# A change to a kernel

A Trainium2 kernel in Tile. Each change is traced through the code before it is run; then its result is given, and at the end why.

## The reference

~~~python
import numpy as np
import jax
import jax.numpy as jnp
def _softmax(x, axis=-1):
    return jax.nn.softmax(x, axis=axis)
def _gelu(x):
    return jax.nn.gelu(x, approximate=True)
def _silu(x):
    return jax.nn.silu(x)
def _sigmoid(x):
    return jax.nn.sigmoid(x)
def _layernorm(x, axis=-1, eps=1e-05):
    m = jnp.mean(x, axis=axis, keepdims=True)
    v = jnp.var(x, axis=axis, keepdims=True)
    return (x - m) / jnp.sqrt(v + eps)
def _scatter_add(tgt, idx, src, axis=0):
    return tgt.at[idx].add(src)
def _segment_sum(src, seg, n):
    return jax.ops.segment_sum(src, seg, n)
kernel_name = 'mk_recurrent_d1_jaxref_r4_bd9711'
def setup_inputs(seed: int=0):
    np.random.seed(seed)
    _w = jnp.asarray
    def _L0_attn_setup():
        import jax, jax.numpy as jnp
        import numpy as np
        BH = 32
        BW = 32
        key = jax.random.key(seed)
        k1, k2, k3, k4 = jax.random.split(key, 4)
        B, S, K, N = (2, 512, 1024, 1024)
        data = jax.random.normal(k1, (B, S, K), dtype=jnp.float32)
        weight = jax.random.normal(k2, (N, K), dtype=jnp.float32) * 0.02
        bias = jax.random.normal(k3, (N,), dtype=jnp.float32) * 0.02
        Nb, Kb = (N // BH, K // BW)
        block_on = jax.random.uniform(k4, (Nb, Kb)) < 0.3
        mask = jnp.repeat(jnp.repeat(block_on, BH, axis=0), BW, axis=1).astype(jnp.int32)
        return {'data': data, 'mask': mask, 'weight': weight, 'bias': bias}
    _L0_attn_in = _L0_attn_setup()
    def _L0_ffn_setup():
        import jax, jax.numpy as jnp
        import numpy as np
        import math
        B, S, IN, OUT = (4, 512, 1024, 1024)
        E, R, K = (8, 64, 128)
        SCALE = 64.0 / 64.0
        MULTIPLIER = 1.0
        key = jax.random.key(seed)
        ks = jax.random.split(key, 6)
        return {'x': jax.random.normal(ks[0], (B, S, IN), jnp.float32), 'W_org': jax.random.normal(ks[1], (OUT, IN), jnp.float32) * 0.02, 'lora_down': jax.random.normal(ks[2], (E, IN, R), jnp.float32) * 0.02, 'lora_up': jax.random.normal(ks[3], (E, R, OUT), jnp.float32) * 0.02, 'lora_keys': jax.random.normal(ks[4], (E, K), jnp.float32), 'Wq': jax.random.normal(ks[5], (K, IN), jnp.float32) * 0.02}
    _L0_ffn_in = _L0_ffn_setup()
    _d = {'L0_attn_data': _L0_attn_in['data'], 'L0_attn_mask': _L0_attn_in['mask'], 'L0_attn_weight': _L0_attn_in['weight'], 'L0_attn_bias': _L0_attn_in['bias'], 'L0_ffn_W_org': _L0_ffn_in['W_org'], 'L0_ffn_lora_down': _L0_ffn_in['lora_down'], 'L0_ffn_lora_up': _L0_ffn_in['lora_up'], 'L0_ffn_lora_keys': _L0_ffn_in['lora_keys'], 'L0_ffn_Wq': _L0_ffn_in['Wq']}
    _x0 = _d['L0_attn_data']
    _d['L0_attn_data'] = jax.random.normal(jax.random.fold_in(jax.random.key(seed), 1), (2, 1024, 1024), dtype=_x0.dtype)
    del _x0
    return _d
def reference(L0_attn_data, L0_attn_mask, L0_attn_weight, L0_attn_bias, L0_ffn_W_org, L0_ffn_lora_down, L0_ffn_lora_up, L0_ffn_lora_keys, L0_ffn_Wq):
    def _L0_attn_ref(data, mask, weight, bias):
        import jax, jax.numpy as jnp
        import numpy as np
        BH = 32
        BW = 32
        N, K = weight.shape
        Nb, Kb = (N // BH, K // BW)
        bm = mask.reshape(Nb, BH, Kb, BW).sum(axis=(1, 3)) > 0
        wb = weight.reshape(Nb, BH, Kb, BW) * bm[:, None, :, None].astype(weight.dtype)
        w = wb.reshape(N, K)
        out = jnp.einsum('bsk,nk->bsn', data, w) + bias
        return out
    def _L0_ffn_ref(x, W_org, lora_down, lora_up, lora_keys, Wq):
        import jax, jax.numpy as jnp
        import numpy as np
        import math
        B, S, IN, OUT = (4, 512, 1024, 1024)
        E, R, K = (8, 64, 128)
        SCALE = 64.0 / 64.0
        MULTIPLIER = 1.0
        base = jnp.einsum('bsi,oi->bso', x, W_org)
        q = jnp.einsum('bi,ki->bk', x.mean(axis=1), Wq)
        scores = jnp.einsum('bk,ek->be', q, lora_keys) / math.sqrt(K)
        coeffs = jax.nn.softmax(scores, axis=-1)
        h = jnp.einsum('bsi,eir->bser', x, lora_down)
        delta = jnp.einsum('be,bser,ero->bso', coeffs, h, lora_up)
        return base + delta * (SCALE * MULTIPLIER)
    x = L0_attn_data
    xn = _layernorm(x, axis=-1)
    s = _L0_attn_ref(xn, L0_attn_mask, L0_attn_weight, L0_attn_bias)
    g = _silu(_L0_ffn_ref(xn, L0_ffn_W_org, L0_ffn_lora_down, L0_ffn_lora_up, L0_ffn_lora_keys, L0_ffn_Wq))
    x = x + s * g
    return x
_drawn_inputs = setup_inputs
def setup_inputs(seed=0):
    import zlib
    import numpy as np
    out = dict(_drawn_inputs(seed))
    spreads = {}
    factors = {'L0_attn_bias': 8.0,
     'L0_ffn_lora_down': 8.0,
     'L0_ffn_lora_up': 8.0,
     'L0_ffn_lora_keys': 8.0,
     'L0_ffn_Wq': 8.0}
    for name, (base, spread) in spreads.items():
        noise = np.random.default_rng([zlib.crc32(name.encode()), seed]).standard_normal(out[name].shape)
        drawn = base * np.exp(spread * noise) if base else spread * noise
        out[name] = jnp.asarray(drawn.astype(out[name].dtype))
    for name, factor in factors.items():
        out[name] = (out[name] * factor).astype(out[name].dtype)
    return out
~~~

## The kernel

This version passes the check below.

~~~python
import math
from contextlib import ExitStack
import concourse.bass as bass
import concourse.tile as tile
from concourse import mybir
from concourse._compat import with_exitstack
from concourse.masks import make_identity
F32 = mybir.dt.float32
F32R = mybir.dt.float32r
BF16 = mybir.dt.bfloat16
I32 = mybir.dt.int32
AF = mybir.ActivationFunctionType
ALU = mybir.AluOpType
AX = mybir.AxisListType
P = 128
B = 2
S = 1024
D = 1024
NKT = D // P
NH = 512
NQ = 256
TPB = S // P
E_, R_, KQ = 8, 64, 128
EPS = 1e-5
NWARM = 13
NWARM2 = 8
@with_exitstack
def kernel_body(
    ctx: ExitStack,
    tc: tile.TileContext,
    x: bass.AP,
    xT: bass.AP,
    mask: bass.AP,
    wT: bass.AP,
    bias: bass.AP,
    worgT: bass.AP,
    down: bass.AP,
    up: bass.AP,
    keysT: bass.AP,
    wq: bass.AP,
    out: bass.AP,
):
    nc = tc.nc
    cpool = ctx.enter_context(tc.tile_pool(name="const", bufs=1))
    wpool = ctx.enter_context(tc.tile_pool(name="wslot", bufs=2))
    xpool = ctx.enter_context(tc.tile_pool(name="xg", bufs=2))
    cupool = ctx.enter_context(tc.tile_pool(name="cu", bufs=1))
    stash_p = ctx.enter_context(tc.tile_pool(name="stash", bufs=8))
    nat = ctx.enter_context(tc.tile_pool(name="nat", bufs=3))
    stage = ctx.enter_context(tc.tile_pool(name="stage", bufs=2))
    small = ctx.enter_context(tc.tile_pool(name="small", bufs=2))
    ps_acc = ctx.enter_context(tc.tile_pool(name="ps_acc", bufs=4, space=bass.MemoryType.PSUM))
    ps_w = ctx.enter_context(tc.tile_pool(name="ps_w", bufs=2, space=bass.MemoryType.PSUM))
    ps_s = ctx.enter_context(tc.tile_pool(name="ps_s", bufs=2, space=bass.MemoryType.PSUM))
    ident = cpool.tile([P, P], F32, name="ident")
    make_identity(nc, ident)
    ones_r = cpool.tile([P, P], F32R, name="ones_r")
    nc.vector.memset(ones_r.bitcast(F32), 1.0)
    inv_s = cpool.tile([P, P], F32R, name="inv_s")
    nc.vector.memset(inv_s.bitcast(F32), 1.0 / S)
    mhalf = cpool.tile([P, 1], F32, name="mhalf")
    nc.vector.memset(mhalf, -0.5)
    ebase = cpool.tile([P, E_], F32, name="ebase")
    nc.vector.memset(ebase, math.e)
    expand = cpool.tile([P, NKT * P], BF16, name="expand")
    nc.vector.memset(expand, 1.0)
    ex4 = expand.rearrange("p (kb i) -> p kb i", i=32)
    nc.gpsimd.affine_select(
        out=ex4, in_=ex4, compare_op=ALU.is_ge, fill=0.0, base=0,
        pattern=[[-4, 32], [0, 32]], channel_multiplier=1,
    )
    nc.gpsimd.affine_select(
        out=ex4, in_=ex4, compare_op=ALU.is_ge, fill=0.0, base=3,
        pattern=[[4, 32], [0, 32]], channel_multiplier=-1,
    )
    pick4 = cpool.tile([P, 4], F32, name="pick4")
    nc.vector.tensor_reduce(pick4, ident.rearrange("p (a j) -> p j a", j=4), AX.X, ALU.add)
    keys_sb = cpool.tile([P, E_], F32, name="keys_sb")
    bias_bc = cpool.tile([P, D], F32, name="bias_bc")
    wq_sb = cpool.tile([P, D], F32, name="wq_sb")
    m_sb = cpool.tile([P, NKT, 32], F32, name="m_sb")
    rstd = cpool.tile([P, B * TPB], F32, name="rstd")
    acc = [cpool.tile([P, D], F32, name=f"acc{b}", tag="acc") for b in range(B)]
    xg = {}
    negm = {}
    stat = {}
    def bn(t, xn, h):
        if t not in stat:
            stat[t] = small.tile([P, 2, 6], F32, name="st", bufs=4)
        nc.vector.bn_stats(stat[t][:, h, :], xn[:, h * NH : (h + 1) * NH])
    def rstd_of(t):
        mv = small.tile([P, 2], F32, name="mv", bufs=10)
        nc.vector.bn_aggr(mv, stat[t])
        ve = small.tile([P, 1], F32, name="ve", bufs=3)
        nc.vector.tensor_scalar(ve, mv[:, 1:2], EPS, None, ALU.add)
        nc.gpsimd.tensor_tensor(rstd[:, t : t + 1], ve, mhalf, ALU.pow)
        negm[t] = mv[:, 0:1]
    def shift_of(t):
        mr = small.tile([P, 1], F32, name="mr", bufs=3)
        nc.vector.tensor_scalar(mr, negm[t], rstd[:, t : t + 1], -1.0, ALU.mult, ALU.mult)
        stat[t] = mr
    def norm(t, src, dst):
        nc.scalar.activation(dst, src, AF.Identity, bias=stat[t], scale=rstd[:, t : t + 1])
    natural = {}
    def nat_stats(b, i):
        t = b * TPB + i
        xn = nat.tile([P, D], F32, name="xnat", tag="nat")
        nc.sync.dma_start(xn, x[t * P : (t + 1) * P, :])
        bn(t, xn, 0)
        bn(t, xn, 1)
        rstd_of(t)
        natural[t] = xn
    def nat_norm(b, i):
        t = b * TPB + i
        xn = natural[t]
        shift_of(t)
        norm(t, xn, acc[b] if i == 0 else xn)
    def nat_add(b, i):
        if i > 0:
            nc.vector.tensor_tensor(acc[b], acc[b], natural.pop(b * TPB + i), ALU.add)
    def group(b, g):
        if (b, g) not in xg:
            xg[(b, g)] = xpool.tile([P, NKT, 2, NH], F32R, name="xgrp", tag="xg")
        return xg[(b, g)]
    turned = {}
    def turn(key, src_cols):
        pool, tag = ((ps_s, "ps_s"), (ps_w, "psw"))[len(turned) % 2]
        pt = pool.tile([P, 4, P], F32, name="pt", tag=tag)
        for k in range(4):
            nc.tensor.transpose(pt[:, k, :], src_cols(k), ident)
        turned[key] = pt
    mean_ps = {}
    staged = {}
    def spread_means(b, g):
        dh = stage.tile([P, 4, P], F32R, name="dh", tag="st", bufs=6)
        dl = stage.tile([P, 4, P], F32R, name="dl", tag="st", bufs=6)
        for j in range(4):
            m = negm[b * TPB + 4 * g + j]
            nc.vector.tensor_scalar(dh[:, j, :], ident, m, None, ALU.mult)
            nc.vector.scalar_tensor_tensor(
                dl[:, j, :], ident, m, dh[:, j, :].bitcast(F32), ALU.mult, ALU.subtract
            )
        ps = ps_s.tile([P, NH], F32, name="mean_ps", tag="ps_s")
        nc.tensor.matmul(ps, lhsT=ones_r, rhs=dh.rearrange("p j t -> p (j t)"), start=True, stop=False)
        nc.tensor.matmul(ps, lhsT=ones_r, rhs=dl.rearrange("p j t -> p (j t)"), start=False, stop=True)
        mean_ps[(b, g)] = ps
    def xprep(b, g, kt):
        dst = group(b, g)
        t0 = b * S + g * NH
        st = stage.tile([P, NH], F32, name="xt", tag="st", bufs=6)
        nc.sync.dma_start(st, xT[kt * P : (kt + 1) * P, t0 : t0 + NH])
        nc.vector.tensor_tensor(st, st, mean_ps[(b, g)], ALU.subtract)
        nc.scalar.copy(dst[:, kt, 0, :], st)
        staged[("x", g, kt)] = st
    def xprep_lo(b, g, kt):
        st = staged.pop(("x", g, kt))
        dst = group(b, g)
        nc.vector.tensor_tensor(dst[:, kt, 1, :], st, dst[:, kt, 0, :].bitcast(F32), ALU.subtract)
    def xpreps(b, g, kts):
        for kt in kts:
            xprep(b, g, kt)
        for kt in kts:
            xprep_lo(b, g, kt)
    msum = {}
    spread = {}
    def mask_sum(qr, c, mt, eng, part=0):
        if qr not in msum:
            msum[qr] = small.tile([P, 2, 2], F32, name="s2")
        o = msum[qr][:, part, c : c + 1]
        if eng is nc.scalar:
            nc.scalar.activation(mt.bitcast(F32), mt, AF.Copy, accum_out=o)
        else:
            nc.vector.tensor_reduce(o, mt, AX.X, ALU.add)
    def mask_join(qr):
        m = msum[qr]
        nc.vector.tensor_tensor(m[:, 0, 1:2], m[:, 0, 1:2], m[:, 1, 1:2], ALU.add)
    def mask_spread(qr):
        r4 = small.tile([P, 2, 4], BF16, name="r4")
        nc.vector.scalar_tensor_tensor(
            r4, msum[qr][:, 0, :].unsqueeze(2).to_broadcast([P, 2, 4]), 0.0,
            pick4.unsqueeze(1).to_broadcast([P, 2, 4]), ALU.is_gt, ALU.mult,
        )
        spread[qr] = r4
    def mask_apply_mm(qr):
        r4 = spread[qr]
        mp = ps_s.tile([P, NKT, 8], F32, name="mp", tag="ps_s")
        for kt in range(NKT):
            nc.tensor.matmul(
                mp[:, kt, :], lhsT=expand[:, kt * P : (kt + 1) * P],
                rhs=r4.rearrange("p a b -> p (a b)"), start=True, stop=True,
            )
        spread[qr] = mp
    def mask_apply_cp(qr):
        nc.vector.tensor_copy(m_sb[:, :, 8 * qr : 8 * (qr + 1)], spread[qr])
    def mask_part(qr, c):
        mt = nat.tile([P, D], I32, name="mt", tag="nat")
        nc.sync.dma_start(mt, mask[2 * qr + c])
        mask_sum(qr, c, mt, nc.vector)
        if c == 1:
            mask_spread(qr)
            mask_apply_mm(qr)
            mask_apply_cp(qr)
    def new_slot():
        return wpool.tile([P, NKT, 2, NH], F32R, name="slot", tag="w")
    def s_mul(dst, h, kt):
        st = stage.tile([P, NH], F32, name="ws", tag="st", bufs=6)
        nc.sync.dma_start(st, wT[kt * P : (kt + 1) * P, h * NH : (h + 1) * NH])
        v = st.rearrange("p (b i) -> p b i", i=32)
        nc.vector.tensor_tensor(
            v, v, m_sb[:, kt, 16 * h : 16 * (h + 1)].unsqueeze(2).to_broadcast([P, 16, 32]), ALU.mult
        )
        nc.scalar.copy(dst[:, kt, 0, :], st)
        staged[("s", h, kt)] = st
    def s_lo(dst, h, kt):
        st = staged.pop(("s", h, kt))
        nc.vector.tensor_tensor(dst[:, kt, 1, :], st, dst[:, kt, 0, :].bitcast(F32), ALU.subtract)
    csel = {}
    def coeffs(b):
        def halves():
            hi = nat.tile([P, 2, NH], F32R, name="mh", tag="nat")
            lo = nat.tile([P, 2, NH], F32R, name="ml", tag="nat")
            nc.scalar.copy(hi, acc[b].rearrange("p (h n) -> p h n", h=2))
            nc.vector.tensor_tensor(lo, acc[b].rearrange("p (h n) -> p h n", h=2), hi.bitcast(F32), ALU.subtract)
            csel[b] = hi, lo
        def query():
            hi, lo = csel[b]
            qh = small.tile([P, 2], F32, name="qh")
            for h in range(2):
                mp = ps_s.tile([P, NH], F32, name="mxp", tag="ps_s")
                nc.tensor.matmul(mp, lhsT=inv_s, rhs=hi[:, h, :], start=True, stop=False)
                nc.tensor.matmul(mp, lhsT=inv_s, rhs=lo[:, h, :], start=False, stop=True)
                junk = stage.tile([P, NH], F32, name="junk", tag="g", bufs=2)
                nc.vector.scalar_tensor_tensor(
                    junk, mp, 1.0, wq_sb[:, h * NH : (h + 1) * NH], ALU.mult, ALU.mult, accum_out=qh[:, h : h + 1]
                )
            qb = small.tile([P, P], F32, name="qb", bufs=1)
            nc.vector.tensor_tensor(
                qb, qh[:, 0:1].to_broadcast([P, P]), qh[:, 1:2].to_broadcast([P, P]), ALU.add
            )
            csel[b] = qb
        def scores():
            sp = ps_s.tile([P, E_], F32, name="sp", tag="ps_s")
            nc.tensor.matmul(sp, lhsT=csel[b], rhs=keys_sb, start=True, stop=True)
            sc = small.tile([P, E_], F32, name="sc")
            nc.vector.tensor_scalar(sc, sp, 1.0 / math.sqrt(KQ), None, ALU.mult)
            mx = small.tile([P, 1], F32, name="mx")
            nc.vector.tensor_reduce(mx, sc, AX.X, ALU.max)
            nc.vector.tensor_scalar(sc, sc, mx, None, ALU.subtract)
            ex = small.tile([P, E_], F32, name="ex")
            nc.gpsimd.tensor_tensor(ex, ebase, sc, ALU.pow)
            csel[b] = ex
        def soft():
            ex = csel[b]
            sm = small.tile([P, 1], F32, name="sm")
            nc.vector.tensor_reduce(sm, ex, AX.X, ALU.add)
            rs = small.tile([P, 1], F32, name="rs")
            nc.vector.reciprocal(rs, sm)
            c = small.tile([P, 4], F32, name="c")
            e2 = ex.rearrange("p (j two) -> p two j", two=2)
            for h in range(2):
                q = slice(64 * h, 64 * (h + 1))
                nc.vector.tensor_scalar(c[q, :], e2[q, h, :], rs[q, :], None, ALU.mult)
            csel[b] = c
        return halves, query, scores, soft
    cu = {}
    def scale_up(b, h):
        t = cupool.tile([P, 4, 2, NH], F32R, name="cut", tag="cu")
        for c in range(4):
            st = stage.tile([P, NH], F32, name="us", tag="st", bufs=6)
            nc.sync.dma_start(st, up[c * P : (c + 1) * P, h * NH : (h + 1) * NH])
            s = csel[b][:, c : c + 1]
            hi = t[:, c, 0, :]
            nc.scalar.activation(hi, st, AF.Copy, scale=s)
            nc.vector.scalar_tensor_tensor(
                t[:, c, 1, :], st, s, hi.bitcast(F32), ALU.mult, ALU.subtract
            )
        cu[(b, h)] = t
    def y_prep(b, h, kt):
        ds = stage.tile([P, 4, P], F32, name="ds", tag="st", bufs=6)
        nc.sync.dma_start(ds, down[kt])
        ws = stage.tile([P, NH], F32, name="wo", tag="st", bufs=6)
        nc.sync.dma_start(ws, worgT[kt * P : (kt + 1) * P, h * NH : (h + 1) * NH])
        dhi = stage.tile([P, 4, P], F32R, name="dhi", bufs=2)
        dlo = stage.tile([P, 4, P], F32R, name="dlo", bufs=2)
        nc.scalar.copy(dhi, ds)
        nc.vector.tensor_tensor(dlo, ds, dhi.bitcast(F32), ALU.subtract)
        staged[(b, h, kt)] = dhi, dlo, ws
    def y_mul(b, h, kt):
        dhi, dlo, ws = staged[(b, h, kt)]
        u = cu[(b, h)]
        ps = ps_w.tile([P, NH], F32, name="psw", tag="psw")
        for c in range(4):
            nc.tensor.matmul(ps, lhsT=dhi[:, c, :], rhs=u[:, c, 0, :], start=c == 0, stop=False)
            nc.tensor.matmul(ps, lhsT=dhi[:, c, :], rhs=u[:, c, 1, :], start=False, stop=False)
            nc.tensor.matmul(ps, lhsT=dlo[:, c, :], rhs=u[:, c, 0, :], start=False, stop=c == 3)
        staged[(b, h, kt)] = ps, ws
    def y_sum(b, h, kt):
        ps, ws = staged[(b, h, kt)]
        nc.vector.tensor_tensor(ws, ws, ps, ALU.add)
    def y_hi(dst, b, h, kt):
        nc.scalar.copy(dst[:, kt, 0, :], staged[(b, h, kt)][1])
    def y_add(dst, b, h, kt):
        y_sum(b, h, kt)
        y_hi(dst, b, h, kt)
    def y_lo(dst, b, h, kt):
        ps, ws = staged.pop((b, h, kt))
        nc.vector.tensor_tensor(dst[:, kt, 1, :], ws, dst[:, kt, 0, :].bitcast(F32), ALU.subtract)
    def y_fin(dst, b, h, kt):
        y_add(dst, b, h, kt)
        y_lo(dst, b, h, kt)
    stash = {}
    def open_gemm(b, i, w, c0=0, n=NH):
        ps = ps_acc.tile([P, NH], F32, name="acc_ps", tag="acc_ps")[:, :n]
        g, j = divmod(i, 4)
        xs = xg[(b, g)]
        cols = slice(j * P, (j + 1) * P)
        wc = slice(c0, c0 + n)
        def part(k0, k1):
            for kt in range(k0, k1):
                nc.tensor.matmul(ps, lhsT=xs[:, kt, 0, cols], rhs=w[:, kt, 0, wc], start=kt == 0, stop=False)
                nc.tensor.matmul(ps, lhsT=xs[:, kt, 0, cols], rhs=w[:, kt, 1, wc], start=False, stop=False)
                nc.tensor.matmul(ps, lhsT=xs[:, kt, 1, cols], rhs=w[:, kt, 0, wc], start=False, stop=kt == NKT - 1)
        return ps, part
    def gemm(b, i, w, c0=0, n=NH):
        ps, part = open_gemm(b, i, w, c0, n)
        part(0, NKT)
        return ps
    def s_evac(o, ps, b, i, c0, n):
        if b == 0:
            nc.vector.tensor_tensor(o, ps, bias_bc[:, c0 : c0 + n], ALU.add)
        else:
            t = b * TPB + i
            nc.vector.scalar_tensor_tensor(
                o, ps, rstd[:, t : t + 1], bias_bc[:, c0 : c0 + n], ALU.mult, ALU.add
            )
    def y_evac(o, ps, b, i):
        t = b * TPB + i
        nc.scalar.activation(o, ps, AF.Silu, scale=1.0 if b == 0 else rstd[:, t : t + 1])
    def quarter_evac(i, qr, ps):
        if qr == 0:
            stash[(0, 0, i)] = stash_p.tile([P, NH], F32, name="stash", tag="stash")
        c0 = qr * NQ
        s_evac(stash[(0, 0, i)][:, c0 : c0 + NQ], ps, 0, i, c0, NQ)
    def tile_evac(kind, b, h, i, ps):
        mine = stash_p.tile([P, NH], F32, name="stash", tag="stash")
        if kind == "s":
            s_evac(mine, ps, b, i, h * NH, NH)
        else:
            y_evac(mine, ps, b, i)
        stash[(b, h, i)] = mine
    def final_evac(kind, b, h, i, ps, res):
        t = b * TPB + i
        mine = stage.tile([P, NH], F32, name="mine", tag="g", bufs=2)
        if kind == "s":
            s_evac(mine, ps, b, i, h * NH, NH)
        else:
            y_evac(mine, ps, b, i)
        nc.vector.tensor_tensor(mine, mine, stash[(b, h, i)], ALU.mult)
        nc.vector.tensor_tensor(res, res, mine, ALU.add)
        nc.sync.dma_start(out[t * P : (t + 1) * P, h * NH : (h + 1) * NH], res)
    def final_s_ahead(b, h, i, res):
        gate = stash[(b, h, i)]
        t = stage.tile([P, NH], F32, name="bg", tag="g", bufs=2)
        nc.vector.tensor_tensor(t, gate, bias_bc[:, h * NH : (h + 1) * NH], ALU.mult)
        nc.vector.tensor_tensor(res, res, t, ALU.add)
        nc.vector.tensor_scalar(gate, gate, rstd[:, b * TPB + i : b * TPB + i + 1], None, ALU.mult)
    def final_s(b, h, i, ps, res, c0=0, n=NH):
        t = b * TPB + i
        gate = stash[(b, h, i)]
        c = slice(c0, c0 + n)
        nc.vector.tensor_tensor(gate[:, c], ps, gate[:, c], ALU.mult)
        nc.vector.tensor_tensor(res[:, c], res[:, c], gate[:, c], ALU.add)
        nc.sync.dma_start(out[t * P : (t + 1) * P, h * NH + c0 : h * NH + c0 + n], res[:, c])
    pending = []
    def flush():
        while pending:
            pending.pop(0)()
    def phase(kind, b, h, w, final, jobs, last=False):
        for i in range(TPB):
            t = b * TPB + i
            if final:
                res = stage.tile([P, NH], F32, name="res", tag="res", bufs=3)
                nc.sync.dma_start(res, x[t * P : (t + 1) * P, h * NH : (h + 1) * NH])
            flush()
            if last and i == TPB - 1:
                final_s_ahead(b, h, i, res)
                for c0 in range(0, NH, NQ):
                    final_s(b, h, i, gemm(b, i, w, c0, NQ), res, c0, NQ)
                return
            ps = gemm(b, i, w)
            if final:
                pending.append(J(final_evac, kind, b, h, i, ps, res))
            else:
                pending.append(J(tile_evac, kind, b, h, i, ps))
            for job in jobs(i):
                job()
    J = lambda f, *a: (lambda: f(*a))
    s0 = new_slot()
    ramp = wpool.tile([P, 4, 2, D], F32, name="ramp", tag="w")
    mh = [ramp[:, q, :, :].bitcast(I32) for q in range(2)]
    wh = [ramp[:, 2 + q, :, :].rearrange("p a (k n) -> p (a k) n", n=NQ) for q in range(2)]
    xlate = cupool.tile([P, 4, D], F32, name="xlate", tag="cu")
    xr = [acc[0]] + [nat.tile([P, D], F32, name="xnat", tag="nat") for _ in range(3)]
    xr += [xlate[:, j, :] for j in range(4)]
    g0 = group(0, 0)
    g1 = group(0, 1)
    def x_load(i, parts=1):
        n = D // parts
        for h in range(parts):
            nc.sync.dma_start(xr[i][:, h * n : (h + 1) * n], x[i * P : (i + 1) * P, h * n : (h + 1) * n])
    def mask_load(q):
        for c in range(2):
            nc.sync.dma_start(mh[q][:, c, :], mask[2 * q + c])
    def w_load(q, k0):
        nc.sync.dma_start(
            wh[q][:, k0 : k0 + 4, :],
            wT[k0 * P : (k0 + 4) * P, q * NQ : (q + 1) * NQ].rearrange("(k p) n -> p k n", p=P),
        )
    def w_mul(q, k0, eng):
        v = wh[q][:, k0 : k0 + 2, :].rearrange("p k (b i) -> p k b i", i=32)
        eng.tensor_tensor(
            v, v, m_sb[:, k0 : k0 + 2, 8 * q : 8 * (q + 1)].unsqueeze(3).to_broadcast([P, 2, 8, 32]), ALU.mult
        )
    def w_hi(q, k0):
        nc.scalar.copy(s0[:, k0 : k0 + 2, 0, q * NQ : (q + 1) * NQ], wh[q][:, k0 : k0 + 2, :])
    def w_lo(q, k0, eng=nc.vector):
        c = slice(q * NQ, (q + 1) * NQ)
        eng.tensor_tensor(
            s0[:, k0 : k0 + 2, 1, c], wh[q][:, k0 : k0 + 2, :], s0[:, k0 : k0 + 2, 0, c].bitcast(F32), ALU.subtract
        )
    def x_turn(i, h):
        turn((i, h), lambda k: xr[i][:, (4 * h + k) * P : (4 * h + k + 1) * P])
    def x_hi(i, h):
        nc.scalar.copy(g0[:, 4 * h : 4 * h + 4, 0, i * P : (i + 1) * P], turned[(i, h)])
    def x_lo(i, h):
        c = slice(i * P, (i + 1) * P)
        nc.vector.tensor_tensor(
            g0[:, 4 * h : 4 * h + 4, 1, c], turned[(i, h)], g0[:, 4 * h : 4 * h + 4, 0, c].bitcast(F32), ALU.subtract
        )
    def x_stats(i, h):
        bn(i, xr[i], h)
    def x_norm(i, parts=1):
        n = D // parts
        for h in range(parts):
            v = xr[i][:, h * n : (h + 1) * n]
            nc.scalar.activation(v, v, AF.Identity, bias=stat[i], scale=rstd[:, i : i + 1])
    def late_turn(kt):
        turn(kt, lambda j: xlate[:, j, kt * P : (kt + 1) * P])
    def late_split(kt):
        pt = turned[kt].rearrange("p j t -> p (j t)")
        hi = g1[:, kt, 0, :]
        nc.scalar.copy(hi, pt)
        nc.vector.tensor_tensor(g1[:, kt, 1, :], pt, hi.bitcast(F32), ALU.subtract)
    def add_acc(i, eng):
        eng.tensor_tensor(acc[0], acc[0], xr[i], ALU.add)
    with tc.manual_schedule(engines={mybir.EngineType.PE, mybir.EngineType.DVE, mybir.EngineType.Activation, mybir.EngineType.Pool}):
        x_load(0, 2)
        x_load(1)
        mask_load(0)
        w_load(0, 0)
        w_load(0, 4)
        x_load(2)
        mask_load(1)
        x_load(3)
        w_load(1, 0)
        w_load(1, 4)
        nc.sync.dma_start(bias_bc, bias.partition_broadcast(P))
        for i in range(4, 8):
            x_load(i)
        nc.sync.dma_start(wq_sb, wq)
        nc.sync.dma_start(keys_sb, keysT)
        warm = ps_acc.tile([P, 4, P], F32, name="warm", tag="acc_ps")
        def warm_up(n):
            for _ in range(n):
                nc.tensor.matmul(
                    warm, lhsT=ones_r, rhs=ones_r.unsqueeze(1).to_broadcast([P, 4, P]), start=True, stop=True
                )
        warm_up(NWARM)
        x_stats(0, 0)
        x_stats(0, 1)
        rstd_of(0)
        shift_of(0)
        x_norm(0, 2)
        x_turn(0, 0)
        x_turn(0, 1)
        warm_up(NWARM2)
        x_stats(1, 0)
        x_stats(1, 1)
        rstd_of(1)
        mask_sum(0, 0, mh[0][:, 0, :], nc.vector)
        x_hi(0, 0)
        mask_sum(0, 1, mh[0][:, 1, NH:], nc.scalar, 1)
        mask_sum(0, 1, mh[0][:, 1, :NH], nc.vector)
        mask_join(0)
        mask_spread(0)
        shift_of(1)
        mask_apply_mm(0)
        warm_up(2)
        mask_apply_cp(0)
        x_hi(0, 1)
        x_norm(1, 2)
        w_mul(0, 0, nc.vector)
        w_mul(0, 2, nc.gpsimd)
        x_lo(0, 0)
        x_turn(1, 0)
        x_turn(1, 1)
        warm_up(2)
        w_hi(0, 0)
        w_lo(0, 0)
        w_hi(0, 2)
        p0, t0 = open_gemm(0, 0, s0, 0, NQ)
        p1, t1 = open_gemm(0, 1, s0, 0, NQ)
        t0(0, 2)
        w_lo(0, 2)
        t0(2, 4)
        x_hi(1, 0)
        x_lo(1, 0)
        w_mul(0, 4, nc.gpsimd)
        w_mul(0, 6, nc.gpsimd)
        t1(0, 4)
        x_lo(0, 1)
        w_hi(0, 4)
        x_hi(1, 1)
        x_stats(2, 0)
        x_stats(2, 1)
        w_lo(0, 4, nc.gpsimd)
        w_hi(0, 6)
        w_lo(0, 6, nc.gpsimd)
        rstd_of(2)
        mask_sum(1, 0, mh[1][:, 0, :], nc.scalar)
        t0(4, 8)
        x_lo(1, 1)
        shift_of(2)
        x_norm(2, 2)
        x_stats(3, 0)
        x_stats(3, 1)
        t1(4, 7)
        x_turn(2, 0)
        t1(7, 8)
        x_hi(2, 0)
        x_turn(2, 1)
        rstd_of(3)
        x_lo(2, 0)
        x_hi(2, 1)
        shift_of(3)
        x_norm(3, 2)
        x_lo(2, 1)
        mask_sum(1, 1, mh[1][:, 1, :], nc.vector)
        mask_spread(1)
        p2, t2 = open_gemm(0, 2, s0, 0, NQ)
        t2(0, 4)
        x_turn(3, 0)
        t2(4, 6)
        x_hi(3, 0)
        mask_apply_mm(1)
        t2(6, 8)
        x_turn(3, 1)
        x_lo(3, 0)
        x_hi(3, 1)
        mask_apply_cp(1)
        for k0 in range(0, 8, 2):
            w_mul(1, k0, nc.vector if k0 < 4 else nc.gpsimd)
        x_lo(3, 1)
        p3, t3 = open_gemm(0, 3, s0, 0, NQ)
        t3(0, 8)
        for k0 in range(0, 8, 2):
            w_hi(1, k0)
        w_lo(1, 0)
        quarter_evac(0, 0, p0)
        w_lo(1, 2)
        x_stats(4, 0)
        w_lo(1, 4, nc.gpsimd)
        w_lo(1, 6, nc.gpsimd)
        x_stats(4, 1)
        rstd_of(4)
        q0, u0 = open_gemm(0, 0, s0, NQ, NQ)
        u0(0, 8)
        quarter_evac(1, 0, p1)
        shift_of(4)
        x_norm(4)
        x_stats(5, 0)
        x_stats(5, 1)
        quarter_evac(2, 0, p2)
        x_stats(6, 0)
        rstd_of(5)
        x_stats(6, 1)
        q1, u1 = open_gemm(0, 1, s0, NQ, NQ)
        u1(0, 8)
        shift_of(5)
        x_norm(5)
        rstd_of(6)
        x_stats(7, 0)
        x_stats(7, 1)
        q2, u2 = open_gemm(0, 2, s0, NQ, NQ)
        u2(0, 8)
        quarter_evac(3, 0, p3)
        shift_of(6)
        x_norm(6)
        rstd_of(7)
        quarter_evac(0, 1, q0)
        shift_of(7)
        x_norm(7)
        for i in range(1, 5):
            add_acc(i, nc.gpsimd)
        q3, u3 = open_gemm(0, 3, s0, NQ, NQ)
        u3(0, 6)
        quarter_evac(1, 1, q1)
        for kt in range(3):
            late_turn(kt)
        late_split(0)
        u3(6, 8)
        late_turn(3)
        for kt in range(1, 5):
            late_split(kt)
            late_turn(3 + kt)
        quarter_evac(2, 1, q2)
        q4, u4 = open_gemm(0, 4, s0)
        u4(0, 2)
        for kt in range(5, 8):
            late_split(kt)
        u4(2, 8)
        quarter_evac(3, 1, q3)
        for i in range(5, 8):
            add_acc(i, nc.vector)
        halves, query, scores, soft = coeffs(0)
        y00 = new_slot()
        y_prep(0, 0, 0)
        halves()
        q5, u5 = open_gemm(0, 5, s0)
        u5(0, 8)
        tile_evac("s", 0, 0, 4, q4)
        q6, u6 = open_gemm(0, 6, s0)
        u6(0, 2)
        query()
        tile_evac("s", 0, 0, 5, q5)
        u6(2, 5)
        scores()
        soft()
        scale_up(0, 0)
        y_prep(0, 0, 1)
        u6(5, 8)
        tile_evac("s", 0, 0, 6, q6)
        q7, u7 = open_gemm(0, 7, s0)
        u7(0, 8)
        for k in range(NKT):
            y_mul(0, 0, k)
            if k == 0:
                tile_evac("s", 0, 0, 7, q7)
            y_sum(0, 0, k)
            if k + 2 < NKT:
                y_prep(0, 0, k + 2)
            y_hi(y00, 0, 0, k)
            y_lo(y00, 0, 0, k)
        def mix_jobs(dst, b, h, i):
            if i == 0:
                y_prep(b, h, 0)
            if i + 1 < NKT:
                y_prep(b, h, i + 1)
            y_mul(b, h, i)
            if i + 1 < NKT:
                pending.insert(0, J(y_add, dst, b, h, i))
                pending.append(J(y_lo, dst, b, h, i))
            else:
                pending.insert(0, J(y_fin, dst, b, h, i))
        y01 = new_slot()
        def jobs_b(i):
            if i == 0:
                yield J(scale_up, 0, 1)
            yield J(mix_jobs, y01, 0, 1, i)
            if 1 <= i <= 4:
                yield J(mask_part, 2 + (i - 1) // 2, (i - 1) % 2)
            if i >= 4:
                yield J(nat_stats, 1, i - 4)
            if i >= 5:
                yield J(nat_norm, 1, i - 5)
                yield J(nat_add, 1, i - 5)
        phase("y", 0, 0, y00, True, jobs_b)
        s1 = new_slot()
        steps = coeffs(1)
        def jobs_c(i):
            yield J(s_mul, s1, 1, i)
            if i < 5:
                yield J(nat_norm, 1, 3 + i)
            if i < 4:
                yield J(nat_stats, 1, 4 + i)
            yield J(s_lo, s1, 1, i)
            if i < 5:
                yield J(nat_add, 1, 3 + i)
            if i >= 4:
                yield steps[i - 4]
            if i == 7:
                yield J(scale_up, 1, 1)
        phase("y", 0, 1, y01, False, jobs_c)
        y11 = new_slot()
        def jobs_d(i):
            yield J(mix_jobs, y11, 1, 1, i)
            if i == 3:
                yield J(spread_means, 1, 0)
            if i == 5:
                yield J(spread_means, 1, 1)
            if 4 <= i < 7:
                yield J(xpreps, 1, 0, range(3 * i - 12, min(8, 3 * i - 9)))
        phase("s", 0, 1, s1, True, jobs_d)
        def jobs_e(i):
            if i < 4:
                yield J(xpreps, 1, 1, range(2 * i, 2 * i + 2))
            if i == 6:
                yield J(scale_up, 1, 0)
        phase("s", 1, 1, s1, False, jobs_e)
        y10 = new_slot()
        phase("y", 1, 1, y11, True, lambda i: [J(mix_jobs, y10, 1, 0, i)])
        s0 = new_slot()
        phase("y", 1, 0, y10, False, lambda i: [J(s_mul, s0, 0, i), J(s_lo, s0, 0, i)])
        phase("s", 1, 0, s0, True, lambda i: [], last=True)
_ORDER = ["x", "xT", "mask", "wT", "bias", "worgT", "down", "up", "keysT", "wq"]
def _layout(inputs):
    import numpy as np
    a = {k: np.asarray(v) for k, v in inputs.items()}
    x = a["L0_attn_data"].reshape(B * S, D)
    mask = a["L0_attn_mask"].reshape(8, 4, 32, 32, 32).transpose(0, 3, 1, 2, 4).reshape(8, P, D)
    down = (
        a["L0_ffn_lora_down"].transpose(0, 2, 1).reshape(4, P, NKT, P).transpose(2, 1, 0, 3)
    )
    return {
        "x": x,
        "xT": x.T,
        "mask": mask,
        "wT": a["L0_attn_weight"].T,
        "bias": a["L0_attn_bias"],
        "worgT": a["L0_ffn_W_org"].T,
        "down": down,
        "up": a["L0_ffn_lora_up"].reshape(E_ * R_, D),
        "keysT": a["L0_ffn_lora_keys"].T,
        "wq": a["L0_ffn_Wq"],
    }
def kernel(**inputs):
    import numpy as np
    import concourse.bacc as bacc
    from concourse.bass_utils import run_bass_kernel_spmd
    nc = bacc.Bacc("TRN2", target_bir_lowering=False, num_devices=1, dynamic_dma_scratch_size=SCRATCH)
    arrays, args = {}, []
    laid = _layout(inputs)
    for name in _ORDER:
        v = np.ascontiguousarray(laid[name])
        arrays[f"in_{name}_dram"] = v
        args.append(
            nc.dram_tensor(f"in_{name}_dram", v.shape, mybir.dt.from_np(v.dtype), kind="ExternalInput").ap()
        )
    args.append(nc.dram_tensor("out_0_dram", (B * S, D), F32, kind="ExternalOutput").ap())
    with tile.TileContext(nc, schedule_with_timeline_sim=True) as tc:
        kernel_body(tc, *args)
    r = run_bass_kernel_spmd(nc, [arrays], core_ids=[0])
    return r.results[0]["out_0_dram"].reshape(B, S, D)
SCRATCH = 1024
~~~

## The check

Each version is built for the chip and then run in the instruction-level simulator with its race detector on. The run must end, and the outputs must be finite and agree with the reference within bounds. A version can fail by a data race, a semaphore race, a deadlock, NaN or inf, wrong values, a read of memory that it has not written, or a refusal by the build. The simulator fills memory that was never written with NaN and refuses most reads of bytes that still belong to an earlier tile. Tile gives a tile its slot at its first write; tiles of one tag take their slots in the order in which the code first writes them, while other ready work may be reordered; a deadlock over slots is found when the kernel is built. The race detector takes semaphore waits and drains, with what follows from them, as order. Queue order serves between TensorE's matmuls and transposes, except in the row-tile case below; on another engine it does not order a compute instruction's write after an earlier compute instruction's read, whatever the distance. It also counts as data races, when nothing orders them, two engines on one PSUM bank and 32-partition quadrant, reads included; two matmuls from different row tiles of one tiling mode into one bank and quadrant; and two Pool instructions in which different Q7 cores both read or both write the same 16 partitions, the cores being counted from each operand's start partition. A wait on an engine's compute instruction covers its earlier compute instructions. Most reads of SBUF or PSUM bytes last written under another tensor's name are refused, padding included.

## Change 1, to the kernel above

~~~diff
--- before.py
+++ after.py
@@ -152,10 +152,10 @@
         nc.vector.tensor_tensor(st, st, mean_ps[(b, g)], ALU.subtract)
         nc.scalar.copy(dst[:, kt, 0, :], st)
         staged[("x", g, kt)] = st
-    def xprep_lo(b, g, kt):
+    def xprep_lo(b, g, kt, eng=nc.vector):
         st = staged.pop(("x", g, kt))
         dst = group(b, g)
-        nc.vector.tensor_tensor(dst[:, kt, 1, :], st, dst[:, kt, 0, :].bitcast(F32), ALU.subtract)
+        eng.tensor_tensor(dst[:, kt, 1, :], st, dst[:, kt, 0, :].bitcast(F32), ALU.subtract)
     def xpreps(b, g, kts):
         for kt in kts:
             xprep(b, g, kt)
@@ -404,6 +404,7 @@
     xr += [xlate[:, j, :] for j in range(4)]
     g0 = group(0, 0)
     g1 = group(0, 1)
+    sums = {}
     def x_load(i, parts=1):
         n = D // parts
         for h in range(parts):
@@ -439,6 +440,13 @@
         )
     def x_stats(i, h):
         bn(i, xr[i], h)
+    def mean_sum(i):
+        sums[i] = small.tile([P, 1], F32, name="sum")
+        nc.scalar.activation(xr[i], xr[i], AF.Copy, accum_out=sums[i])
+    def mean_of(i):
+        m = small.tile([P, 1], F32, name="mean")
+        nc.vector.tensor_scalar(m, sums[i], 1.0 / D, None, ALU.mult)
+        negm[i] = m
     def x_norm(i, parts=1):
         n = D // parts
         for h in range(parts):
@@ -565,62 +573,68 @@
         t3(0, 8)
         for k0 in range(0, 8, 2):
             w_hi(1, k0)
+        mean_sum(6)
+        mean_sum(7)
         w_lo(1, 0)
         quarter_evac(0, 0, p0)
         w_lo(1, 2)
-        x_stats(4, 0)
         w_lo(1, 4, nc.gpsimd)
         w_lo(1, 6, nc.gpsimd)
+        x_stats(4, 0)
         x_stats(4, 1)
         rstd_of(4)
         q0, u0 = open_gemm(0, 0, s0, NQ, NQ)
         u0(0, 8)
-        quarter_evac(1, 0, p1)
-        shift_of(4)
-        x_norm(4)
         x_stats(5, 0)
         x_stats(5, 1)
+        quarter_evac(1, 0, p1)
+        rstd_of(5)
+        mean_of(6)
+        mean_of(7)
+        q1, u1 = open_gemm(0, 1, s0, NQ, NQ)
+        u1(0, 6)
+        spread_means(0, 1)
+        u1(6, 8)
         quarter_evac(2, 0, p2)
-        x_stats(6, 0)
-        rstd_of(5)
-        x_stats(6, 1)
-        q1, u1 = open_gemm(0, 1, s0, NQ, NQ)
-        u1(0, 8)
+        shift_of(4)
         shift_of(5)
-        x_norm(5)
-        rstd_of(6)
-        x_stats(7, 0)
-        x_stats(7, 1)
+        for kt in range(2):
+            xprep(0, 1, kt)
+        xprep_lo(0, 1, 0)
+        quarter_evac(3, 0, p3)
         q2, u2 = open_gemm(0, 2, s0, NQ, NQ)
         u2(0, 8)
-        quarter_evac(3, 0, p3)
+        q3, u3 = open_gemm(0, 3, s0, NQ, NQ)
+        u3(0, 8)
+        for kt in range(2, 6):
+            xprep(0, 1, kt)
+            xprep_lo(0, 1, kt - 1)
+        quarter_evac(0, 1, q0)
+        add_acc(1, nc.gpsimd)
+        xprep(0, 1, 6)
+        xprep_lo(0, 1, 5)
+        xprep(0, 1, 7)
+        xprep_lo(0, 1, 6, nc.gpsimd)
+        xprep_lo(0, 1, 7)
+        add_acc(2, nc.gpsimd)
+        add_acc(3, nc.gpsimd)
+        q4, u4 = open_gemm(0, 4, s0)
+        u4(0, 8)
+        quarter_evac(1, 1, q1)
+        for i in range(6, 8):
+            x_stats(i, 0)
+            x_stats(i, 1)
+        quarter_evac(2, 1, q2)
+        rstd_of(6)
+        rstd_of(7)
+        x_norm(4)
+        x_norm(5)
+        quarter_evac(3, 1, q3)
         shift_of(6)
+        shift_of(7)
         x_norm(6)
-        rstd_of(7)
-        quarter_evac(0, 1, q0)
-        shift_of(7)
         x_norm(7)
-        for i in range(1, 5):
-            add_acc(i, nc.gpsimd)
-        q3, u3 = open_gemm(0, 3, s0, NQ, NQ)
-        u3(0, 6)
-        quarter_evac(1, 1, q1)
-        for kt in range(3):
-            late_turn(kt)
-        late_split(0)
-        u3(6, 8)
-        late_turn(3)
-        for kt in range(1, 5):
-            late_split(kt)
-            late_turn(3 + kt)
-        quarter_evac(2, 1, q2)
-        q4, u4 = open_gemm(0, 4, s0)
-        u4(0, 2)
-        for kt in range(5, 8):
-            late_split(kt)
-        u4(2, 8)
-        quarter_evac(3, 1, q3)
-        for i in range(5, 8):
+        for i in range(4, 8):
             add_acc(i, nc.vector)
         halves, query, scores, soft = coeffs(0)
         y00 = new_slot()
~~~

### Trace

1. The hunks, in order.
 - `xprep_lo` gains `eng=nc.vector`; same operands: stage tag "st", group tile.
 - `sums = {}` is new.
 - `mean_sum(i)`: ScalarE Copy of `xr[i]` in place with `accum_out` into small tag "sum" (2 slots). `mean_of(i)`: small tag "mean" (2 slots), sets `negm[i]`.
 - The schedule: `late_turn`/`late_split` calls leave; `spread_means(0, 1)` and `xprep(0, 1, kt)`/`xprep_lo(0, 1, kt)` for kt 0..7 now fill `g1`; `x_norm(4..7)` move after `u4`; u3, the quarter evacuations and the `add_acc` calls are reordered, and `add_acc(4)` goes to VectorE.
 - `s_evac`, `y_evac`, `tile_evac` and `final_evac` are untouched.

2. `mean_sum(6)` and `mean_sum(7)`. The input is loaded by `x_load(6)` and `x_load(7)` into `xlate`, all 1024 columns, before ScalarE reads. The Copy writes back the same fp32 values. `mean_of` multiplies by 1.0 / D, giving the row mean in `[P, 1]`. Two sums and two means fit the two slots each. The later `x_stats(6, ...)` reads what ScalarE rewrote, a cross-engine dependence that Tile tracks. `accum_out` on this engine already appears in `mask_sum`. Closed.

3. Does `spread_means(0, 1)` find all four means? It reads `negm[0 * 8 + 4 + j]`, j = 0..3, that is 4, 5, 6, 7. `rstd_of(4)` and `rstd_of(5)` set `mv[:, 0:1]`; `mean_of(6)` and `mean_of(7)` set the others. All four lines precede the call. A later `rstd_of(6)` rebinds `negm[6]` to its mv for `shift_of(6)`, with the same mean. The mv tag has 10 slots and only 8 batch-0 rows by then. Closed.

4. PE order: `u1(0, 6)`, two mean matmuls, `u1(6, 8)`. Can this lock? The mean matmuls wait on VectorE's dh and dl, which wait on `quarter_evac(1, 0, p1)` and the means. None of those needs `u1(6, 8)`. p1 ended at `t1(7, 8)`. The mean bank is a ps_s slot whose prior holders (turned tiles, `mp`) were read by `x_hi`, `x_lo` and `mask_apply_cp` earlier. No cycle.

5. ps_acc, four slots. warm, p0, p1, p2 are the first four; p3 takes warm's. q0 takes p0's after `quarter_evac(0, 0, p0)`; q1 takes p1's after `quarter_evac(1, 0, p1)`; q2 takes p2's after its evacuation, which follows `spread_means` on VectorE; q3 takes p3's, whose evacuation is written before q2. q4 needs `quarter_evac(0, 1, q0)`, which stands before `u4`. q5, q6, q7 need q1, q2, q3, evacuated before `halves()`. All releases precede. No deadlock here.

6. Stage tag "st", six slots. dh, dl, x0, x1, x2, x3 fill them. x4 reuses dh and x5 reuses dl after the mean matmuls. x6 needs `xprep_lo(0, 1, 0)`, written early; x7 needs `xprep_lo(0, 1, 1)`, in the kt = 2 trip. `y_prep(0, 0, 0)` takes two more slots, those of x2 and x3, whose lo lines run in the kt = 3 and kt = 4 trips. Every pop from `staged` follows its `xprep`: first trip kt = 2 pops 1; middle trip kt = 4 pops 3; last trip kt = 5 pops 4; then 5, 6 and 7 follow 6 and 7. All eight lo halves are written. Closed.

7. Is the Pool `xprep_lo(0, 1, 6, nc.gpsimd)` legal? Its operands are st in SBUF and `g1[:, 6, ...]` in SBUF, all starting at partition 0, no PSUM. The Trainium skill's page GPSIMD Engine Reference bars Pool from PSUM, and gives core k the partitions 16k to 16k+15, so neighbouring Pool instructions split alike. The acc adds share that split. Closed.

8. Small tag "mr", three slots: mr4 and mr5 are first written before `xprep`, mr6 and mr7 after `x_norm(5)`. mr7 reuses mr4's slot, freed by `x_norm(4)`, which precedes on ScalarE and needs nothing from mr7. Stats tag "st" in small has four slots, freed by each `bn_aggr`. The raw `xr[4]` is normalised before `add_acc(4)`, so acc holds normalised sums. Closed.

9. What does `g1` now contain? Before, `late_turn` transposed `xlate` after `x_norm`, which applied `scale=rstd[:, i : i + 1]` and the shift, so `g1` held (x − mean) · rstd. Now `xprep` does `tensor_tensor(st, st, mean_ps[(b, g)], ALU.subtract)`, then `copy` into the hi half, and `xprep_lo` the remainder. `g1` holds x − mean, without rstd. Does anything multiply it in later?

10. For tiles 4..7 of batch 0, `tile_evac("s", 0, 0, 4, q4)` calls `s_evac` with b = 0, whose branch is `if b == 0: ... tensor_tensor(o, ps, bias_bc[...], ALU.add)`: no rstd. The else branch with `rstd[:, t : t + 1]` serves b = 1 only. `y_evac` uses `scale=1.0 if b == 0`. Later phases "y" 0,0, "y" 0,1 and "s" 0,1 all take `xg[(0, 1)]` for i = 4..7 (divmod gives g = 1) and the same b == 0 branches. The weights are shared with tiles 0..3, so they cannot carry it either. Nothing closes this.

11. How large is it? Rows are 1024 standard normal draws, so a row's deviation scatters about 1 by 1/sqrt(2048), near 2.2 percent, up to 6 or 7 percent over 512 rows. Both s (its product part) and silu's argument are off by that factor. s's product has spread near 0.35 and the lora factors of 8 make the gate reach several units, so outputs are off by some hundredths typically and by tenths at the tail. The kernel carries hi/lo splits for all GEMMs, far finer than that. The values stay finite.

12. Weighing: slots, orders and Pool operands close. The one fault that stands is on every schedule: rows 512..1023 of batch 0 lose their rstd factor, since `g1` is only centred while the b == 0 evacuations do not scale. The forecast is wrong finite values; the remaining doubt is whether the bound, not printed, is loose enough to accept about two percent on a quarter of the rows.

Verdict before the run: it gives wrong values (chance of passing: 8 in 100).

### Result

The version gave wrong values.

~~~text
output 0 (2, 1024, 1024): relative error 3.150e-02 (under 2e-2 is asked for); farthest at (0, 905, 905): 280.2166748046875 for 255.76641845703125
~~~

## Why change 1 failed

Another version passed the same check. Against the failing version:

~~~diff
--- before.py
+++ after.py
@@ -132,17 +132,10 @@
     mean_ps = {}
     staged = {}
     def spread_means(b, g):
-        dh = stage.tile([P, 4, P], F32R, name="dh", tag="st", bufs=6)
-        dl = stage.tile([P, 4, P], F32R, name="dl", tag="st", bufs=6)
+        ps = ps_s.tile([P, 4, P], F32, name="mean_ps", tag="ps_s")
         for j in range(4):
-            m = negm[b * TPB + 4 * g + j]
-            nc.vector.tensor_scalar(dh[:, j, :], ident, m, None, ALU.mult)
-            nc.vector.scalar_tensor_tensor(
-                dl[:, j, :], ident, m, dh[:, j, :].bitcast(F32), ALU.mult, ALU.subtract
-            )
-        ps = ps_s.tile([P, NH], F32, name="mean_ps", tag="ps_s")
-        nc.tensor.matmul(ps, lhsT=ones_r, rhs=dh.rearrange("p j t -> p (j t)"), start=True, stop=False)
-        nc.tensor.matmul(ps, lhsT=ones_r, rhs=dl.rearrange("p j t -> p (j t)"), start=False, stop=True)
+            nc.tensor.transpose(ps[:, j, :], negm[b * TPB + 4 * g + j].to_broadcast([P, P]), ident)
+        ps = ps.rearrange("p j t -> p (j t)")
         mean_ps[(b, g)] = ps
     def xprep(b, g, kt):
         dst = group(b, g)
@@ -326,7 +319,7 @@
         part(0, NKT)
         return ps
     def s_evac(o, ps, b, i, c0, n):
-        if b == 0:
+        if b == 0 and i < 4:
             nc.vector.tensor_tensor(o, ps, bias_bc[:, c0 : c0 + n], ALU.add)
         else:
             t = b * TPB + i
@@ -335,7 +328,7 @@
             )
     def y_evac(o, ps, b, i):
         t = b * TPB + i
-        nc.scalar.activation(o, ps, AF.Silu, scale=1.0 if b == 0 else rstd[:, t : t + 1])
+        nc.scalar.activation(o, ps, AF.Silu, scale=1.0 if t < 4 else rstd[:, t : t + 1])
     def quarter_evac(i, qr, ps):
         if qr == 0:
             stash[(0, 0, i)] = stash_p.tile([P, NH], F32, name="stash", tag="stash")
@@ -539,6 +532,7 @@
         t0(4, 8)
         x_lo(1, 1)
         shift_of(2)
+        add_acc(1, nc.gpsimd)
         x_norm(2, 2)
         x_stats(3, 0)
         x_stats(3, 1)
@@ -551,6 +545,7 @@
         x_lo(2, 0)
         x_hi(2, 1)
         shift_of(3)
+        add_acc(2, nc.gpsimd)
         x_norm(3, 2)
         x_lo(2, 1)
         mask_sum(1, 1, mh[1][:, 1, :], nc.vector)
@@ -591,6 +586,7 @@
         rstd_of(5)
         mean_of(6)
         mean_of(7)
+        add_acc(3, nc.gpsimd)
         q1, u1 = open_gemm(0, 1, s0, NQ, NQ)
         u1(0, 6)
         spread_means(0, 1)
@@ -610,14 +606,11 @@
             xprep(0, 1, kt)
             xprep_lo(0, 1, kt - 1)
         quarter_evac(0, 1, q0)
-        add_acc(1, nc.gpsimd)
         xprep(0, 1, 6)
         xprep_lo(0, 1, 5)
         xprep(0, 1, 7)
         xprep_lo(0, 1, 6, nc.gpsimd)
         xprep_lo(0, 1, 7)
-        add_acc(2, nc.gpsimd)
-        add_acc(3, nc.gpsimd)
         q4, u4 = open_gemm(0, 4, s0)
         u4(0, 8)
         quarter_evac(1, 1, q1)
~~~

The change fills `g1` by a different route. Before, `late_turn` transposed rows that `x_norm` had already scaled by `scale=rstd[:, i : i + 1]`, so the group held (x − mean) · rstd. Now `xprep` only subtracts `mean_ps` and `xprep_lo` stores the remainder, so `g1` holds x − mean. Nothing restores the factor. `s_evac` takes `if b == 0` and adds the bias alone, and `y_evac` uses `scale=1.0 if b == 0`, for tiles 4 to 7 of batch 0 in every phase. In the passing kernel the normalised `xlate` made those branches right, and batch 1, which is centred the same way, takes the `rstd` branch.

The worst element reported, row 905 of batch 0, lies in tile 7, since 7 · 128 = 896. There 280.2 stands for 255.8, about 9.6 percent high.

The repair narrows the branches to `if b == 0 and i < 4` and `1.0 if t < 4`, so tiles 4 to 7 get their `rstd`. That cures the fault. The transposed means and the earlier `add_acc` calls do not bear on it. The rule comes from the code: a row factor left out of the operand must still reach the product, at evacuation or through a factor that the product is multiplied by, as in `final_s_ahead`. A chip would compute the same wrong values (not run).

The trace in hindsight. Steps 9 and 10 decided it: `g1` is centred only, and the `b == 0` branches never scale. The result settles the doubt of step 12, whether the bound accepts the error: 3.150e-02 against 2e-2. Step 11 is false in "by tenths at the tail": the message shows 280.2 for 255.8, off by about 24.5 at the farthest element, because both factors carry the row error and the output there is in the hundreds. Its "the gate reach several units" is likely too small for the same reason. Step 12's "about two percent" is low as well: it counts the row error once, while s and the gate both carry it into their product. The recounted slots of steps 5 and 6 hold.

To carry over. When a change swaps a normalised GEMM operand for one that is only centred, check every evacuation branch that reads those tiles for the missing row factor.
